# Seven 1000-row embedding lookups moved from indirect DMA to one-hot matmuls, with the transposes interleaved into the layer pipeline

A Trainium2 kernel in raw Bass, reviewed for correctness before it was run.

## The reference

~~~python
import numpy as np
import jax
import jax.numpy as jnp
def _softmax(x, axis=-1):
    return jax.nn.softmax(x, axis=axis)
def _gelu(x):
    return jax.nn.gelu(x, approximate=True)
def _silu(x):
    return jax.nn.silu(x)
def _sigmoid(x):
    return jax.nn.sigmoid(x)
def _layernorm(x, axis=-1, eps=1e-05):
    m = jnp.mean(x, axis=axis, keepdims=True)
    v = jnp.var(x, axis=axis, keepdims=True)
    return (x - m) / jnp.sqrt(v + eps)
def _scatter_add(tgt, idx, src, axis=0):
    return tgt.at[idx].add(src)
def _segment_sum(src, seg, n):
    return jax.ops.segment_sum(src, seg, n)
kernel_name = 'mk_dlrm_tower_d1_rec_r8_ef52c9'
def setup_inputs(seed: int=0):
    np.random.seed(seed)
    _w = jnp.asarray
    def _rec_inputs():
        import jax
        import jax.numpy as jnp
        _tk = jax.random.key(seed)
        ids = jnp.stack([jax.random.randint(jax.random.fold_in(_tk, 200 + f), (512,), 0, v, jnp.int32) for f, v in enumerate([1250, 12500, 12500, 1250, 125000, 12500, 1250, 1250, 1000, 1000, 1000, 12500, 1000, 12500, 12500, 12500, 1250, 1250, 12500, 1250, 1000, 1000, 1000, 1250, 1250, 1000])], axis=1)
        tbl_0 = 0.05 * jax.random.normal(jax.random.fold_in(_tk, 500 + 0), (1250, 128), jnp.float32)
        tbl_1 = 0.05 * jax.random.normal(jax.random.fold_in(_tk, 500 + 1), (12500, 128), jnp.float32)
        tbl_2 = 0.05 * jax.random.normal(jax.random.fold_in(_tk, 500 + 2), (12500, 128), jnp.float32)
        tbl_3 = 0.05 * jax.random.normal(jax.random.fold_in(_tk, 500 + 3), (1250, 128), jnp.float32)
        tbl_4 = 0.05 * jax.random.normal(jax.random.fold_in(_tk, 500 + 4), (125000, 128), jnp.float32)
        tbl_5 = 0.05 * jax.random.normal(jax.random.fold_in(_tk, 500 + 5), (12500, 128), jnp.float32)
        tbl_6 = 0.05 * jax.random.normal(jax.random.fold_in(_tk, 500 + 6), (1250, 128), jnp.float32)
        tbl_7 = 0.05 * jax.random.normal(jax.random.fold_in(_tk, 500 + 7), (1250, 128), jnp.float32)
        tbl_8 = 0.05 * jax.random.normal(jax.random.fold_in(_tk, 500 + 8), (1000, 128), jnp.float32)
        tbl_9 = 0.05 * jax.random.normal(jax.random.fold_in(_tk, 500 + 9), (1000, 128), jnp.float32)
        tbl_10 = 0.05 * jax.random.normal(jax.random.fold_in(_tk, 500 + 10), (1000, 128), jnp.float32)
        tbl_11 = 0.05 * jax.random.normal(jax.random.fold_in(_tk, 500 + 11), (12500, 128), jnp.float32)
        tbl_12 = 0.05 * jax.random.normal(jax.random.fold_in(_tk, 500 + 12), (1000, 128), jnp.float32)
        tbl_13 = 0.05 * jax.random.normal(jax.random.fold_in(_tk, 500 + 13), (12500, 128), jnp.float32)
        tbl_14 = 0.05 * jax.random.normal(jax.random.fold_in(_tk, 500 + 14), (12500, 128), jnp.float32)
        tbl_15 = 0.05 * jax.random.normal(jax.random.fold_in(_tk, 500 + 15), (12500, 128), jnp.float32)
        tbl_16 = 0.05 * jax.random.normal(jax.random.fold_in(_tk, 500 + 16), (1250, 128), jnp.float32)
        tbl_17 = 0.05 * jax.random.normal(jax.random.fold_in(_tk, 500 + 17), (1250, 128), jnp.float32)
        tbl_18 = 0.05 * jax.random.normal(jax.random.fold_in(_tk, 500 + 18), (12500, 128), jnp.float32)
        tbl_19 = 0.05 * jax.random.normal(jax.random.fold_in(_tk, 500 + 19), (1250, 128), jnp.float32)
        tbl_20 = 0.05 * jax.random.normal(jax.random.fold_in(_tk, 500 + 20), (1000, 128), jnp.float32)
        tbl_21 = 0.05 * jax.random.normal(jax.random.fold_in(_tk, 500 + 21), (1000, 128), jnp.float32)
        tbl_22 = 0.05 * jax.random.normal(jax.random.fold_in(_tk, 500 + 22), (1000, 128), jnp.float32)
        tbl_23 = 0.05 * jax.random.normal(jax.random.fold_in(_tk, 500 + 23), (1250, 128), jnp.float32)
        tbl_24 = 0.05 * jax.random.normal(jax.random.fold_in(_tk, 500 + 24), (1250, 128), jnp.float32)
        tbl_25 = 0.05 * jax.random.normal(jax.random.fold_in(_tk, 500 + 25), (1000, 128), jnp.float32)
        _rk = jax.random.fold_in(_tk, 7)
        r_dense_x = -0.000514642 + 1.00011 * jax.random.normal(jax.random.fold_in(_rk, 101), (512, 128), jnp.float32)
        W_top1 = 0.0456912 * jax.random.normal(jax.random.fold_in(_tk, 801), (479, 512), jnp.float32)
        W_top2 = 0.0441942 * jax.random.normal(jax.random.fold_in(_tk, 802), (512, 256), jnp.float32)
        W_top3 = 0.0625 * jax.random.normal(jax.random.fold_in(_tk, 803), (256, 1), jnp.float32)
        b_top1 = jnp.zeros((512,), jnp.float32)
        b_top2 = jnp.zeros((256,), jnp.float32)
        return (r_dense_x, ids, tbl_0, tbl_1, tbl_2, tbl_3, tbl_4, tbl_5, tbl_6, tbl_7, tbl_8, tbl_9, tbl_10, tbl_11, tbl_12, tbl_13, tbl_14, tbl_15, tbl_16, tbl_17, tbl_18, tbl_19, tbl_20, tbl_21, tbl_22, tbl_23, tbl_24, tbl_25, W_top1, b_top1, W_top2, b_top2, W_top3)
    r_dense_x, ids, tbl_0, tbl_1, tbl_2, tbl_3, tbl_4, tbl_5, tbl_6, tbl_7, tbl_8, tbl_9, tbl_10, tbl_11, tbl_12, tbl_13, tbl_14, tbl_15, tbl_16, tbl_17, tbl_18, tbl_19, tbl_20, tbl_21, tbl_22, tbl_23, tbl_24, tbl_25, W_top1, b_top1, W_top2, b_top2, W_top3 = _rec_inputs()
    def _L0_rec_setup():
        import jax, jax.numpy as jnp
        import numpy as np
        F = 26
        D = 128
        B = 2048
        _TRIU_I, _TRIU_J = np.triu_indices(F + 1, k=1)
        _TRIU_I = jnp.asarray(_TRIU_I)
        _TRIU_J = jnp.asarray(_TRIU_J)
        key = jax.random.key(seed)
        k1, k2 = jax.random.split(key)
        sparse_x = jax.random.normal(k1, (B, F, D), dtype=jnp.float32)
        dense_x = jax.random.normal(k2, (B, D), dtype=jnp.float32)
        return {'sparse_x': sparse_x, 'dense_x': dense_x}
    _L0_rec_all = _L0_rec_setup()
    _L0_rec_in = {k: v for k, v in _L0_rec_all.items() if k in ()}
    del _L0_rec_all
    return {'r_dense_x': r_dense_x, 'ids': ids, 'tbl_0': tbl_0, 'tbl_1': tbl_1, 'tbl_2': tbl_2, 'tbl_3': tbl_3, 'tbl_4': tbl_4, 'tbl_5': tbl_5, 'tbl_6': tbl_6, 'tbl_7': tbl_7, 'tbl_8': tbl_8, 'tbl_9': tbl_9, 'tbl_10': tbl_10, 'tbl_11': tbl_11, 'tbl_12': tbl_12, 'tbl_13': tbl_13, 'tbl_14': tbl_14, 'tbl_15': tbl_15, 'tbl_16': tbl_16, 'tbl_17': tbl_17, 'tbl_18': tbl_18, 'tbl_19': tbl_19, 'tbl_20': tbl_20, 'tbl_21': tbl_21, 'tbl_22': tbl_22, 'tbl_23': tbl_23, 'tbl_24': tbl_24, 'tbl_25': tbl_25, 'W_top1': W_top1, 'b_top1': b_top1, 'W_top2': W_top2, 'b_top2': b_top2, 'W_top3': W_top3}
def reference(r_dense_x, ids, tbl_0, tbl_1, tbl_2, tbl_3, tbl_4, tbl_5, tbl_6, tbl_7, tbl_8, tbl_9, tbl_10, tbl_11, tbl_12, tbl_13, tbl_14, tbl_15, tbl_16, tbl_17, tbl_18, tbl_19, tbl_20, tbl_21, tbl_22, tbl_23, tbl_24, tbl_25, W_top1, b_top1, W_top2, b_top2, W_top3):
    import jax
    import jax.numpy as jnp
    def _L0_rec_ref(sparse_x, dense_x):
        import jax, jax.numpy as jnp
        import numpy as np
        F = 26
        D = 128
        B = 2048
        _TRIU_I, _TRIU_J = np.triu_indices(F + 1, k=1)
        _TRIU_I = jnp.asarray(_TRIU_I)
        _TRIU_J = jnp.asarray(_TRIU_J)
        combined = jnp.concatenate([sparse_x, dense_x[:, None, :]], axis=1)
        interact = jnp.einsum('bfd,bgd->bfg', combined, combined)
        return interact[:, _TRIU_I, _TRIU_J]
    e = jnp.stack([tbl_0[ids[:, 0]], tbl_1[ids[:, 1]], tbl_2[ids[:, 2]], tbl_3[ids[:, 3]], tbl_4[ids[:, 4]], tbl_5[ids[:, 5]], tbl_6[ids[:, 6]], tbl_7[ids[:, 7]], tbl_8[ids[:, 8]], tbl_9[ids[:, 9]], tbl_10[ids[:, 10]], tbl_11[ids[:, 11]], tbl_12[ids[:, 12]], tbl_13[ids[:, 13]], tbl_14[ids[:, 14]], tbl_15[ids[:, 15]], tbl_16[ids[:, 16]], tbl_17[ids[:, 17]], tbl_18[ids[:, 18]], tbl_19[ids[:, 19]], tbl_20[ids[:, 20]], tbl_21[ids[:, 21]], tbl_22[ids[:, 22]], tbl_23[ids[:, 23]], tbl_24[ids[:, 24]], tbl_25[ids[:, 25]]], axis=1)
    z = _L0_rec_ref(e, r_dense_x)
    z = z.reshape(z.shape[0], -1)
    h = jnp.concatenate([z, r_dense_x], axis=1)
    h = jnp.maximum(h @ W_top1 + b_top1, 0.0)
    h = jnp.maximum(h @ W_top2 + b_top2, 0.0)
    y = h @ W_top3
    return y
_drawn_inputs = setup_inputs
def setup_inputs(seed=0):
    import zlib
    import numpy as np
    out = dict(_drawn_inputs(seed))
    spreads = {'b_top1': (0.0, 0.1), 'b_top2': (0.0, 0.1)}
    factors = {}
    for name, (base, spread) in spreads.items():
        noise = np.random.default_rng([zlib.crc32(name.encode()), seed]).standard_normal(out[name].shape)
        drawn = base * np.exp(spread * noise) if base else spread * noise
        out[name] = jnp.asarray(drawn.astype(out[name].dtype))
    for name, factor in factors.items():
        out[name] = (out[name] * factor).astype(out[name].dtype)
    return out
~~~

## The kernel before

This version passed the check below.

~~~python
from contextlib import ExitStack
import concourse.bass as bass
from concourse import mybir
F32 = mybir.dt.float32
I32 = mybir.dt.int32
ALU = mybir.AluOpType
ACT = mybir.ActivationFunctionType
P = 128
D = 128
BATCH = 512
TABLES = 26
VECTORS = TABLES + 1
DENSE = TABLES
TILES = BATCH // P
QUADS = 4
ROWS = P // QUADS
PER = 7
COLS = QUADS * PER
GROUP = QUADS
GROUPS = P // GROUP
BANK = 512
GPB = BANK // (GROUP * COLS)
UNIT_BANKS = 2
GPU = GPB * UNIT_BANKS
UNITS = GROUPS // GPU
CHUNK = BANK // P
CHUNKS = -(-VECTORS // CHUNK)
H1, H2 = 512, 256
N1, N2 = H1 // P, H2 // P
def pair_row(i, j):
    i, j = min(i, j), max(i, j)
    return i * VECTORS - i * (i + 1) // 2 + j - i - 1
def build(nc, r_dense_x, ids, tables, w1_pairs, w1_dense, w2, w3, b1, b2, out):
    with ExitStack() as ctx:
        def sb(name, shape, dt=F32):
            return ctx.enter_context(nc.sbuf_tensor(name, shape, dt))
        def psum(name, shape):
            return ctx.enter_context(nc.psum_tensor(name, shape, F32))
        def sem(name):
            return ctx.enter_context(nc.semaphore(name))
        ids_sb = sb("ids_sb", [P, TILES, TABLES], I32)
        rows = sb("rows", [P, TILES, VECTORS, D])
        xt = sb("xt", [P, BATCH, ROWS])
        z = sb("z", [P, TILES, PER, P])
        w1p_sb = sb("w1p_sb", [P, PER, H1])
        w1d_sb = sb("w1d_sb", [P, H1])
        w2_sb = sb("w2_sb", [P, N1, H2])
        w3_sb = sb("w3_sb", [P, N2])
        b1_sb = sb("b1_sb", [P, N1])
        b2_sb = sb("b2_sb", [P, N2])
        h1 = sb("h1", [P, 2, N1, P])
        h2 = sb("h2", [P, 2, N2, P])
        y = sb("y", [1, BATCH])
        ident = sb("ident", [P, P])
        ps_t = psum("ps_t", [P, 2, BANK])
        ps_g = psum("ps_g", [P, 2, UNIT_BANKS, BANK])
        ps_m = psum("ps_m", [P, 2, BANK])
        ids_landed = sem("ids_landed")
        dense_landed = sem("dense_landed")
        w1_landed = sem("w1_landed")
        w23_landed = sem("w23_landed")
        biases_landed = sem("biases_landed")
        rows_landed = [[sem(f"rows_landed_{t}_{c}") for c in range(CHUNKS)] for t in range(TILES)]
        ident_zeroed = sem("ident_zeroed")
        ident_ready = sem("ident_ready")
        pads_zeroed = sem("pads_zeroed")
        transposed = sem("transposed")
        xt_dve = sem("xt_dve")
        xt_act = sem("xt_act")
        gram_done = sem("gram_done")
        z_dve = sem("z_dve")
        z_act = sem("z_act")
        l1_done = sem("l1_done")
        h1_dve = sem("h1_dve")
        h1_act = sem("h1_act")
        l2_done = sem("l2_done")
        h2_act = sem("h2_act")
        l3_done = sem("l3_done")
        y_dve = sem("y_dve")
        y_stored = sem("y_stored")
        def chunk_slots(c):
            return range(c * CHUNK, min((c + 1) * CHUNK, VECTORS))
        def chunks_before(t, parity):
            return len([k for k in range(t * CHUNKS) if k % 2 == parity])
        def move_chunk(copy, k):
            t, c = divmod(k, CHUNKS)
            s = chunk_slots(c)
            src = ps_t[:, k % 2, 0:len(s) * P].rearrange("d (s b) -> d b s", b=P)
            return copy(xt[:, t * P:(t + 1) * P, s.start:s.stop], src)
        def move_gram(copy, n, quads):
            t, u = divmod(n, UNITS)
            for q in quads:
                for r in range(QUADS):
                    src = ps_g[ROWS * q:ROWS * (q + 1), n % 2, :, 0:GPB * GROUP * COLS].rearrange(
                        "p k (g m) -> p k g m", g=GPB)[:, :, :, q * COLS + r * PER:q * COLS + (r + 1) * PER]
                    lo = q * GROUPS + u * GPU
                    dst = z[ROWS * r:ROWS * (r + 1), t, :, lo:lo + GPU].rearrange("p c (k g) -> p k g c", k=UNIT_BANKS)
                    last = copy(dst, src)
            return last
        block = ctx.enter_context(nc.Block())
        @block.sync
        def _(sp):
            sp.dma_start(ids_sb[:], ids.rearrange("(t p) f -> p t f", p=P)).then_inc(ids_landed, 16)
            sp.dma_start(rows[:, :, DENSE, :], r_dense_x.rearrange("(t p) d -> p t d", p=P)).then_inc(dense_landed, 16)
            sp.dma_start(w1d_sb[:], w1_dense).then_inc(w1_landed, 16)
            sp.dma_start(w1p_sb[:], w1_pairs).then_inc(w1_landed, 16)
            sp.dma_start(w2_sb[:], w2.rearrange("(k p) n -> p k n", p=P)).then_inc(w23_landed, 16)
            sp.dma_start(w3_sb[:], w3).then_inc(w23_landed, 16)
            sp.dma_start(b1_sb[:], b1).then_inc(biases_landed, 16)
            sp.dma_start(b2_sb[:], b2).then_inc(biases_landed, 16)
            sp.wait_ge(y_dve, TILES)
            sp.dma_start(out, y[:]).then_inc(y_stored, 16)
            sp.wait_ge(y_stored, 16)
        @block.gpsimd
        def _(pool):
            pool.memset(ident[:], 0.0).then_inc(ident_zeroed, 1)
            pool.wait_ge(ident_zeroed, 1)
            pool.affine_select(out=ident[:], in_=ident[:], compare_op=ALU.not_equal, fill=1.0, base=0,
                               pattern=[[-1, P]], channel_multiplier=1).then_inc(ident_ready, 1)
            pool.wait_ge(ids_landed, 16)
            for t in range(TILES):
                for c in range(CHUNKS):
                    for f in chunk_slots(c):
                        if f != DENSE:
                            pool.indirect_dma_start(
                                out=rows[:, t, f, :], out_offset=None, in_=tables[f],
                                in_offset=bass.IndirectOffsetOnAxis(ap=ids_sb[:, t, f:f + 1], axis=0),
                            ).then_inc(rows_landed[t][c], 16)
        @block.tensor
        def _(pe):
            pe.wait_ge(ident_ready, 1)
            for t in range(TILES):
                for c in range(CHUNKS):
                    k = t * CHUNKS + c
                    s = chunk_slots(c)
                    pe.wait_ge(rows_landed[t][c], 16 * len([f for f in s if f != DENSE]))
                    if DENSE in s:
                        pe.wait_ge(dense_landed, 16)
                    if k >= 2:
                        pe.wait_ge(xt_act if k % 2 else xt_dve, k // 2)
                    for i, f in enumerate(s):
                        last = pe.transpose(ps_t[:, k % 2, i * P:(i + 1) * P], rows[:, t, f, :], ident[:])
                    last.then_inc(transposed, 1)
                pe.wait_ge(pads_zeroed, 1)
                pe.wait_ge(xt_dve, chunks_before(t + 1, 0))
                pe.wait_ge(xt_act, chunks_before(t + 1, 1))
                for u in range(UNITS):
                    n = t * UNITS + u
                    if n >= 2:
                        pe.wait_ge(z_dve, n - 1)
                        pe.wait_ge(z_act, n - 1)
                    for g in range(GPU):
                        b = t * P + (u * GPU + g) * GROUP
                        at = (g % GPB) * GROUP * COLS
                        last = pe.matmul(ps_g[:, n % 2, g // GPB, at:at + GROUP * COLS],
                                         xt[:, b:b + GROUP, :], xt[:, b:b + GROUP, 0:COLS], start=True, stop=True)
                    last.then_inc(gram_done, 1)
                if t == 0:
                    pe.wait_ge(w1_landed, 32)
                if t >= 1:
                    pe.wait_ge(h2_act, t)
                    pe.wait_ge(y_dve, t)
                pe.wait_ge(z_dve, (t + 1) * UNITS)
                pe.wait_ge(z_act, (t + 1) * UNITS)
                dense = xt[:, t * P:(t + 1) * P, DENSE].rearrange("d (g q) -> d q g", q=GROUP)
                for n in range(N1):
                    dst = ps_m[:, n // 2, (n % 2) * P:(n % 2 + 1) * P]
                    pe.matmul(dst, w1d_sb[:, n * P:(n + 1) * P], dense, start=True, stop=False)
                    for c in range(PER):
                        last = pe.matmul(dst, w1p_sb[:, c, n * P:(n + 1) * P], z[:, t, c, :],
                                         start=False, stop=(c == PER - 1))
                    if n % 2:
                        last.then_inc(l1_done, 1)
                if t == 0:
                    pe.wait_ge(w23_landed, 32)
                pe.wait_ge(h1_dve, t + 1)
                pe.wait_ge(h1_act, t + 1)
                for m in range(N2):
                    for n in range(N1):
                        last = pe.matmul(ps_m[:, 0, m * P:(m + 1) * P], w2_sb[:, n, m * P:(m + 1) * P],
                                         h1[:, t % 2, n, :], start=(n == 0), stop=(n == N1 - 1))
                last.then_inc(l2_done, 1)
                pe.wait_ge(h2_act, t + 1)
                for m in range(N2):
                    last = pe.matmul(ps_m[0:1, 1, 0:P], w3_sb[:, m:m + 1], h2[:, t % 2, m, :],
                                     start=(m == 0), stop=(m == N2 - 1))
                last.then_inc(l3_done, 1)
        @block.vector
        def _(dve):
            dve.memset(xt[:, :, VECTORS:ROWS], 0.0).then_inc(pads_zeroed, 1)
            for t in range(TILES):
                for k in range(t * CHUNKS, (t + 1) * CHUNKS):
                    if k % 2 == 0:
                        dve.wait_ge(transposed, k + 1)
                        move_chunk(dve.tensor_copy, k).then_inc(xt_dve, 1)
                for n in range(t * UNITS, (t + 1) * UNITS):
                    dve.wait_ge(gram_done, n + 1)
                    move_gram(dve.tensor_copy, n, (0, 1)).then_inc(z_dve, 1)
                if t == 0:
                    dve.wait_ge(biases_landed, 32)
                dve.wait_ge(l1_done, 2 * t + 1)
                for n in range(N1 // 2):
                    last = dve.tensor_scalar(h1[:, t % 2, n, :], ps_m[:, 0, n * P:(n + 1) * P],
                                             b1_sb[:, n:n + 1], 0.0, ALU.add, ALU.max)
                last.then_inc(h1_dve, 1)
                dve.wait_ge(l3_done, t + 1)
                dve.tensor_copy(y[0:1, t * P:(t + 1) * P].rearrange("p (g q) -> p q g", q=GROUP),
                                ps_m[0:1, 1, 0:P].rearrange("p (q g) -> p q g", q=GROUP)).then_inc(y_dve, 1)
        @block.scalar
        def _(act):
            for t in range(TILES):
                for k in range(t * CHUNKS, (t + 1) * CHUNKS):
                    if k % 2 == 1:
                        act.wait_ge(transposed, k + 1)
                        move_chunk(act.copy, k).then_inc(xt_act, 1)
                for n in range(t * UNITS, (t + 1) * UNITS):
                    act.wait_ge(gram_done, n + 1)
                    move_gram(act.copy, n, (2, 3)).then_inc(z_act, 1)
                if t == 0:
                    act.wait_ge(biases_landed, 32)
                act.wait_ge(l1_done, 2 * t + 2)
                for n in range(N1 // 2, N1):
                    last = act.activation(h1[:, t % 2, n, :], ps_m[:, 1, (n % 2) * P:(n % 2 + 1) * P],
                                          ACT.Relu, bias=b1_sb[:, n:n + 1])
                last.then_inc(h1_act, 1)
                act.wait_ge(l2_done, t + 1)
                for m in range(N2):
                    last = act.activation(h2[:, t % 2, m, :], ps_m[:, 0, m * P:(m + 1) * P],
                                          ACT.Relu, bias=b2_sb[:, m:m + 1])
                last.then_inc(h2_act, 1)
def kernel(**inputs):
    import numpy as np
    import concourse.bacc as bacc
    from concourse.bass_utils import run_bass_kernel_spmd
    w1 = np.asarray(inputs["W_top1"])
    pairs = VECTORS * (VECTORS - 1) // 2
    w1_pairs = np.zeros((P, PER, H1), w1.dtype)
    for column in range(VECTORS):
        for i in range(column + 1, VECTORS):
            w1_pairs[ROWS * (column // PER) + i, column % PER] = w1[pair_row(column, i)]
    arrays = {
        "r_dense_x": np.asarray(inputs["r_dense_x"]),
        "ids": np.asarray(inputs["ids"]),
        **{f"tbl_{f}": np.asarray(inputs[f"tbl_{f}"]) for f in range(TABLES)},
        "w1_pairs": w1_pairs,
        "w1_dense": w1[pairs:],
        "w2": np.asarray(inputs["W_top2"]),
        "w3": np.asarray(inputs["W_top3"]).reshape(N2, P).T,
        "b1": np.asarray(inputs["b_top1"]).reshape(N1, P).T,
        "b2": np.asarray(inputs["b_top2"]).reshape(N2, P).T,
    }
    arrays = {f"{name}_dram": np.ascontiguousarray(a) for name, a in arrays.items()}
    nc = bacc.Bacc("TRN2", target_bir_lowering=False, num_devices=1)
    aps = {name: nc.dram_tensor(name, a.shape, mybir.dt.from_np(a.dtype), kind="ExternalInput").ap()
           for name, a in arrays.items()}
    out = nc.dram_tensor("out_dram", (1, BATCH), F32, kind="ExternalOutput").ap()
    build(nc, aps["r_dense_x_dram"], aps["ids_dram"], [aps[f"tbl_{f}_dram"] for f in range(TABLES)],
          aps["w1_pairs_dram"], aps["w1_dense_dram"], aps["w2_dram"], aps["w3_dram"],
          aps["b1_dram"], aps["b2_dram"], out)
    result = run_bass_kernel_spmd(nc, [arrays], core_ids=[0])
    return result.results[0]["out_dram"].reshape(BATCH, 1)
~~~

## The change

Seven of the tables with exactly 1000 rows are no longer gathered by indirect DMA. Each is loaded whole as a [125, 8·128] tile and split into a float32r high part and a residual. It is then multiplied on TensorE by a one-hot matrix built from the ids, which delivers the embeddings already transposed into `xt`. The other 19 tables keep the gather. From chunk 7 on, their transposes now run between the gram, layer 1 and layer 2 steps of the previous tile, and `z` shrinks to two buffers.

~~~diff
--- before.py
+++ after.py
@@ -1,17 +1,26 @@
 from contextlib import ExitStack
 import concourse.bass as bass
 from concourse import mybir
 F32 = mybir.dt.float32
+F32R = mybir.dt.float32r
 I32 = mybir.dt.int32
 ALU = mybir.AluOpType
 ACT = mybir.ActivationFunctionType
 P = 128
 D = 128
 BATCH = 512
 TABLES = 26
 VECTORS = TABLES + 1
-DENSE = TABLES
+HOT_ROWS = 1000
+HOT = 7
+HOT_CHUNKS = 8
+HOT_P = HOT_ROWS // HOT_CHUNKS
+HOT_DVE = 5
+HOT_ACT = HOT_CHUNKS - HOT_DVE
+HOT_ORDER = (0, 1, 5, 2, 3, 6, 4, 7)
+GATHERED = TABLES - HOT
+DENSE = GATHERED
 TILES = BATCH // P
 QUADS = 4
 ROWS = P // QUADS
 PER = 7
@@ -23,26 +32,38 @@
 UNIT_BANKS = 2
 GPU = GPB * UNIT_BANKS
 UNITS = GROUPS // GPU
 CHUNK = BANK // P
-CHUNKS = -(-VECTORS // CHUNK)
+CHUNKS = -(-(GATHERED + 1) // CHUNK)
 H1, H2 = 512, 256
 N1, N2 = H1 // P, H2 // P
 def pair_row(i, j):
     i, j = min(i, j), max(i, j)
     return i * VECTORS - i * (i + 1) // 2 + j - i - 1
-def build(nc, r_dense_x, ids, tables, w1_pairs, w1_dense, w2, w3, b1, b2, out):
+def slot_tables(row_counts):
+    hot = [f for f, rows in enumerate(row_counts) if rows == HOT_ROWS][:HOT]
+    return [f for f in range(TABLES) if f not in hot], hot
+def build(nc, r_dense_x, ids, hot_ids, codes, gathered_tables, hot_tables, w1_pairs, w1_dense, w2, w3, b1, b2, out):
     with ExitStack() as ctx:
         def sb(name, shape, dt=F32):
             return ctx.enter_context(nc.sbuf_tensor(name, shape, dt))
         def psum(name, shape):
             return ctx.enter_context(nc.psum_tensor(name, shape, F32))
         def sem(name):
             return ctx.enter_context(nc.semaphore(name))
-        ids_sb = sb("ids_sb", [P, TILES, TABLES], I32)
-        rows = sb("rows", [P, TILES, VECTORS, D])
+        ids_sb = sb("ids_sb", [P, TILES, GATHERED], I32)
+        hot_ids_sb = sb("hot_ids_sb", [HOT, BATCH], I32)
+        hot_ids_r = sb("hot_ids_r", [HOT, BATCH], F32R)
+        select = sb("select", [HOT, HOT, HOT_P], F32R)
+        codes_sb = sb("codes_sb", [HOT_P, 2, HOT_CHUNKS])
+        table = sb("table", [HOT_P, 2, HOT_CHUNKS * D])
+        hi = sb("hi", [HOT_P, 2, HOT_CHUNKS * D], F32R)
+        lo = sb("lo", [HOT_P, 2, HOT_CHUNKS * D], F32R)
+        onehot = sb("onehot", [HOT_P, 2, HOT_CHUNKS, BATCH], F32R)
+        distance = sb("distance", [HOT_P, HOT_ACT, BATCH])
+        rows = sb("rows", [P, TILES, GATHERED + 1, D])
         xt = sb("xt", [P, BATCH, ROWS])
-        z = sb("z", [P, TILES, PER, P])
+        z = sb("z", [P, 2, PER, P])
         w1p_sb = sb("w1p_sb", [P, PER, H1])
         w1d_sb = sb("w1d_sb", [P, H1])
         w2_sb = sb("w2_sb", [P, N1, H2])
         w3_sb = sb("w3_sb", [P, N2])
@@ -55,8 +76,21 @@
         ps_t = psum("ps_t", [P, 2, BANK])
         ps_g = psum("ps_g", [P, 2, UNIT_BANKS, BANK])
         ps_m = psum("ps_m", [P, 2, BANK])
         ids_landed = sem("ids_landed")
+        hot_ids_landed = sem("hot_ids_landed")
+        codes_landed = sem("codes_landed")
+        table_landed = [sem(f"table_landed_{i}") for i in range(2)]
+        hot_ids_ready = sem("hot_ids_ready")
+        select_ready = sem("select_ready")
+        hi_ready = sem("hi_ready")
+        lo_ready = sem("lo_ready")
+        ids_spread = sem("ids_spread")
+        hot_dve = sem("hot_dve")
+        hot_act = sem("hot_act")
+        distances = sem("distances")
+        looked_up = sem("looked_up")
+        xt_hot = sem("xt_hot")
         dense_landed = sem("dense_landed")
         w1_landed = sem("w1_landed")
         w23_landed = sem("w23_landed")
         biases_landed = sem("biases_landed")
@@ -78,9 +112,9 @@
         l3_done = sem("l3_done")
         y_dve = sem("y_dve")
         y_stored = sem("y_stored")
         def chunk_slots(c):
-            return range(c * CHUNK, min((c + 1) * CHUNK, VECTORS))
+            return range(c * CHUNK, min((c + 1) * CHUNK, GATHERED + 1))
         def chunks_before(t, parity):
             return len([k for k in range(t * CHUNKS) if k % 2 == parity])
         def move_chunk(copy, k):
             t, c = divmod(k, CHUNKS)
@@ -93,16 +127,31 @@
                 for r in range(QUADS):
                     src = ps_g[ROWS * q:ROWS * (q + 1), n % 2, :, 0:GPB * GROUP * COLS].rearrange(
                         "p k (g m) -> p k g m", g=GPB)[:, :, :, q * COLS + r * PER:q * COLS + (r + 1) * PER]
                     lo = q * GROUPS + u * GPU
-                    dst = z[ROWS * r:ROWS * (r + 1), t, :, lo:lo + GPU].rearrange("p c (k g) -> p k g c", k=UNIT_BANKS)
+                    dst = z[ROWS * r:ROWS * (r + 1), t % 2, :, lo:lo + GPU].rearrange("p c (k g) -> p k g c", k=UNIT_BANKS)
                     last = copy(dst, src)
             return last
+        def transposes_after(t, step):
+            chunks = [k for k in range((t + 1) * CHUNKS, min((t + 2) * CHUNKS, TILES * CHUNKS)) if k >= HOT]
+            cut = {"gram": (None, -2), "layer 1": (-2, -1), "layer 2": (-1, None)}[step]
+            return chunks[slice(*cut)]
         block = ctx.enter_context(nc.Block())
         @block.sync
         def _(sp):
-            sp.dma_start(ids_sb[:], ids.rearrange("(t p) f -> p t f", p=P)).then_inc(ids_landed, 16)
+            def load_table(i):
+                src = hot_tables[i].rearrange("(p c) d -> p (c d)", c=HOT_CHUNKS)
+                if i >= 2:
+                    sp.wait_ge(lo_ready, i - 1)
+                whole = HOT_P // 16 * 16
+                sp.dma_start(table[0:whole, i % 2, :], src[0:whole]).then_inc(table_landed[i % 2], 16)
+                sp.dma_start(table[whole:HOT_P, i % 2, :], src[whole:HOT_P]).then_inc(table_landed[i % 2], 16)
+            sp.dma_start(hot_ids_sb[:], hot_ids).then_inc(hot_ids_landed, 16)
+            load_table(0)
+            load_table(1)
             sp.dma_start(rows[:, :, DENSE, :], r_dense_x.rearrange("(t p) d -> p t d", p=P)).then_inc(dense_landed, 16)
+            for i in range(2, HOT):
+                load_table(i)
             sp.dma_start(w1d_sb[:], w1_dense).then_inc(w1_landed, 16)
             sp.dma_start(w1p_sb[:], w1_pairs).then_inc(w1_landed, 16)
             sp.dma_start(w2_sb[:], w2.rearrange("(k p) n -> p k n", p=P)).then_inc(w23_landed, 16)
             sp.dma_start(w3_sb[:], w3).then_inc(w23_landed, 16)
@@ -122,27 +171,56 @@
                 for c in range(CHUNKS):
                     for f in chunk_slots(c):
                         if f != DENSE:
                             pool.indirect_dma_start(
-                                out=rows[:, t, f, :], out_offset=None, in_=tables[f],
+                                out=rows[:, t, f, :], out_offset=None, in_=gathered_tables[f],
                                 in_offset=bass.IndirectOffsetOnAxis(ap=ids_sb[:, t, f:f + 1], axis=0),
                             ).then_inc(rows_landed[t][c], 16)
         @block.tensor
         def _(pe):
+            def spread_ids(i):
+                for e in range(2):
+                    last = pe.matmul(ps_g[0:HOT_P, e, i % 2, :], select[:, i, :], hot_ids_r[:], start=True, stop=True)
+                last.then_inc(ids_spread, 1)
+            def look_up(i):
+                pe.wait_ge(hi_ready, i + 1)
+                pe.wait_ge(lo_ready, i + 1)
+                if i >= 2:
+                    pe.wait_ge(xt_hot, i - 1)
+                for c in HOT_ORDER:
+                    if c < HOT_DVE:
+                        pe.wait_ge(hot_dve, i * HOT_DVE + c + 1)
+                    else:
+                        pe.wait_ge(hot_act, i * HOT_ACT + c - HOT_DVE + 1)
+                    for half in (hi, lo):
+                        last = pe.matmul(ps_m[:, i % 2, :], half[:, i % 2, c * D:(c + 1) * D], onehot[:, i % 2, c, :],
+                                         start=(c == HOT_ORDER[0] and half is hi),
+                                         stop=(c == HOT_ORDER[-1] and half is lo))
+                last.then_inc(looked_up, 1)
+            def transpose_chunk(k):
+                t, c = divmod(k, CHUNKS)
+                s = chunk_slots(c)
+                pe.wait_ge(rows_landed[t][c], 16 * len([f for f in s if f != DENSE]))
+                if DENSE in s:
+                    pe.wait_ge(dense_landed, 16)
+                if k >= 2:
+                    pe.wait_ge(xt_act if k % 2 else xt_dve, k // 2)
+                for i, f in enumerate(s):
+                    last = pe.transpose(ps_t[:, k % 2, i * P:(i + 1) * P], rows[:, t, f, :], ident[:])
+                last.then_inc(transposed, 1)
+            pe.wait_ge(hot_ids_ready, 1)
+            pe.wait_ge(select_ready, 1)
+            spread_ids(0)
+            spread_ids(1)
             pe.wait_ge(ident_ready, 1)
+            for i in range(HOT):
+                look_up(i)
+                if i + 2 < HOT:
+                    spread_ids(i + 2)
+                transpose_chunk(i)
             for t in range(TILES):
-                for c in range(CHUNKS):
-                    k = t * CHUNKS + c
-                    s = chunk_slots(c)
-                    pe.wait_ge(rows_landed[t][c], 16 * len([f for f in s if f != DENSE]))
-                    if DENSE in s:
-                        pe.wait_ge(dense_landed, 16)
-                    if k >= 2:
-                        pe.wait_ge(xt_act if k % 2 else xt_dve, k // 2)
-                    for i, f in enumerate(s):
-                        last = pe.transpose(ps_t[:, k % 2, i * P:(i + 1) * P], rows[:, t, f, :], ident[:])
-                    last.then_inc(transposed, 1)
-                pe.wait_ge(pads_zeroed, 1)
+                pe.wait_ge(pads_zeroed, 1 + t // 2)
+                pe.wait_ge(xt_hot, HOT)
                 pe.wait_ge(xt_dve, chunks_before(t + 1, 0))
                 pe.wait_ge(xt_act, chunks_before(t + 1, 1))
                 for u in range(UNITS):
                     n = t * UNITS + u
@@ -154,8 +232,10 @@
                         at = (g % GPB) * GROUP * COLS
                         last = pe.matmul(ps_g[:, n % 2, g // GPB, at:at + GROUP * COLS],
                                          xt[:, b:b + GROUP, :], xt[:, b:b + GROUP, 0:COLS], start=True, stop=True)
                     last.then_inc(gram_done, 1)
+                for k in transposes_after(t, "gram"):
+                    transpose_chunk(k)
                 if t == 0:
                     pe.wait_ge(w1_landed, 32)
                 if t >= 1:
                     pe.wait_ge(h2_act, t)
@@ -166,12 +246,14 @@
                 for n in range(N1):
                     dst = ps_m[:, n // 2, (n % 2) * P:(n % 2 + 1) * P]
                     pe.matmul(dst, w1d_sb[:, n * P:(n + 1) * P], dense, start=True, stop=False)
                     for c in range(PER):
-                        last = pe.matmul(dst, w1p_sb[:, c, n * P:(n + 1) * P], z[:, t, c, :],
+                        last = pe.matmul(dst, w1p_sb[:, c, n * P:(n + 1) * P], z[:, t % 2, c, :],
                                          start=False, stop=(c == PER - 1))
                     if n % 2:
                         last.then_inc(l1_done, 1)
+                for k in transposes_after(t, "layer 1"):
+                    transpose_chunk(k)
                 if t == 0:
                     pe.wait_ge(w23_landed, 32)
                 pe.wait_ge(h1_dve, t + 1)
                 pe.wait_ge(h1_act, t + 1)
@@ -179,69 +261,144 @@
                     for n in range(N1):
                         last = pe.matmul(ps_m[:, 0, m * P:(m + 1) * P], w2_sb[:, n, m * P:(m + 1) * P],
                                          h1[:, t % 2, n, :], start=(n == 0), stop=(n == N1 - 1))
                 last.then_inc(l2_done, 1)
+                for k in transposes_after(t, "layer 2"):
+                    transpose_chunk(k)
                 pe.wait_ge(h2_act, t + 1)
                 for m in range(N2):
                     last = pe.matmul(ps_m[0:1, 1, 0:P], w3_sb[:, m:m + 1], h2[:, t % 2, m, :],
                                      start=(m == 0), stop=(m == N2 - 1))
                 last.then_inc(l3_done, 1)
         @block.vector
         def _(dve):
-            dve.memset(xt[:, :, VECTORS:ROWS], 0.0).then_inc(pads_zeroed, 1)
-            for t in range(TILES):
-                for k in range(t * CHUNKS, (t + 1) * CHUNKS):
+            def move_chunks(chunks):
+                for k in chunks:
                     if k % 2 == 0:
                         dve.wait_ge(transposed, k + 1)
                         move_chunk(dve.tensor_copy, k).then_inc(xt_dve, 1)
+            def cut_lo(i):
+                dve.wait_ge(hi_ready, i + 1)
+                if i >= 2:
+                    dve.wait_ge(looked_up, i - 1)
+                dve.tensor_tensor(lo[:, i % 2, :], table[:, i % 2, :], hi[:, i % 2, :].bitcast(F32),
+                                  ALU.subtract).then_inc(lo_ready, 1)
+            half = BATCH // 2
+            dve.memset(xt[:, 0:half, VECTORS:ROWS], 0.0).then_inc(pads_zeroed, 1)
+            dve.wait_ge(ident_ready, 1)
+            dve.tensor_copy(select[:], ident[0:HOT, 0:HOT, None].broadcast_to([HOT, HOT, HOT_P])).then_inc(select_ready, 1)
+            dve.wait_ge(hot_ids_landed, 16)
+            dve.tensor_copy(hot_ids_r[:], hot_ids_sb[:]).then_inc(hot_ids_ready, 1)
+            dve.wait_ge(codes_landed, 16)
+            for i in range(HOT):
+                dve.wait_ge(ids_spread, i + 1)
+                if i >= 2:
+                    dve.wait_ge(looked_up, i - 1)
+                for c in range(HOT_DVE):
+                    if i == 0 and c == 2:
+                        cut_lo(0)
+                    dve.tensor_scalar(onehot[:, i % 2, c, :], ps_g[0:HOT_P, 0, i % 2, :], codes_sb[:, 0, c:c + 1],
+                                      None, ALU.is_equal).then_inc(hot_dve, 1)
+                if i + 1 < HOT:
+                    cut_lo(i + 1)
+                move_chunks(range(i - 1, i) if i else ())
+            dve.memset(xt[:, half:BATCH, VECTORS:ROWS], 0.0).then_inc(pads_zeroed, 1)
+            move_chunks(range(HOT - 1, HOT))
+            for t in range(TILES):
                 for n in range(t * UNITS, (t + 1) * UNITS):
                     dve.wait_ge(gram_done, n + 1)
                     move_gram(dve.tensor_copy, n, (0, 1)).then_inc(z_dve, 1)
+                move_chunks(transposes_after(t, "gram"))
                 if t == 0:
                     dve.wait_ge(biases_landed, 32)
                 dve.wait_ge(l1_done, 2 * t + 1)
                 for n in range(N1 // 2):
                     last = dve.tensor_scalar(h1[:, t % 2, n, :], ps_m[:, 0, n * P:(n + 1) * P],
                                              b1_sb[:, n:n + 1], 0.0, ALU.add, ALU.max)
                 last.then_inc(h1_dve, 1)
+                move_chunks(transposes_after(t, "layer 1"))
+                move_chunks(transposes_after(t, "layer 2"))
                 dve.wait_ge(l3_done, t + 1)
                 dve.tensor_copy(y[0:1, t * P:(t + 1) * P].rearrange("p (g q) -> p q g", q=GROUP),
                                 ps_m[0:1, 1, 0:P].rearrange("p (q g) -> p q g", q=GROUP)).then_inc(y_dve, 1)
         @block.scalar
         def _(act):
-            for t in range(TILES):
-                for k in range(t * CHUNKS, (t + 1) * CHUNKS):
+            def move_chunks(chunks):
+                for k in chunks:
                     if k % 2 == 1:
                         act.wait_ge(transposed, k + 1)
                         move_chunk(act.copy, k).then_inc(xt_act, 1)
+            def cut_hi(i):
+                act.wait_ge(table_landed[i % 2], 32 * (i // 2 + 1))
+                if i >= 2:
+                    act.wait_ge(looked_up, i - 1)
+                act.copy(hi[:, i % 2, :], table[:, i % 2, :]).then_inc(hi_ready, 1)
+            def move_hot(i):
+                act.wait_ge(looked_up, i + 1)
+                act.copy(xt[:, :, DENSE + 1 + i], ps_m[:, i % 2, :]).then_inc(xt_hot, 1)
+            act.dma_start(ids_sb[:], ids).then_inc(ids_landed, 16)
+            act.dma_start(codes_sb[:], codes).then_inc(codes_landed, 16)
+            cut_hi(0)
+            act.wait_ge(codes_landed, 16)
+            for i in range(HOT):
+                act.wait_ge(ids_spread, i + 1)
+                if i >= 2:
+                    act.wait_ge(looked_up, i - 1)
+                for c in range(HOT_ACT):
+                    act.activation(distance[:, c, :], ps_g[0:HOT_P, 1, i % 2, :], ACT.Abs,
+                                   bias=codes_sb[:, 1, HOT_DVE + c:HOT_DVE + c + 1]).then_inc(distances, 1)
+                    if c >= 1:
+                        act.wait_ge(distances, i * HOT_ACT + c)
+                        act.activation(onehot[:, i % 2, HOT_DVE + c - 1, :], distance[:, c - 1, :], ACT.Relu,
+                                       scale=-1.0, bias=1.0).then_inc(hot_act, 1)
+                act.wait_ge(distances, (i + 1) * HOT_ACT)
+                act.activation(onehot[:, i % 2, HOT_CHUNKS - 1, :], distance[:, HOT_ACT - 1, :], ACT.Relu,
+                               scale=-1.0, bias=1.0).then_inc(hot_act, 1)
+                if i >= 1:
+                    move_hot(i - 1)
+                if i + 1 < HOT:
+                    cut_hi(i + 1)
+                move_chunks(range(i - 1, i) if i else ())
+            move_hot(HOT - 1)
+            move_chunks(range(HOT - 1, HOT))
+            for t in range(TILES):
                 for n in range(t * UNITS, (t + 1) * UNITS):
                     act.wait_ge(gram_done, n + 1)
                     move_gram(act.copy, n, (2, 3)).then_inc(z_act, 1)
+                move_chunks(transposes_after(t, "gram"))
                 if t == 0:
                     act.wait_ge(biases_landed, 32)
                 act.wait_ge(l1_done, 2 * t + 2)
                 for n in range(N1 // 2, N1):
                     last = act.activation(h1[:, t % 2, n, :], ps_m[:, 1, (n % 2) * P:(n % 2 + 1) * P],
                                           ACT.Relu, bias=b1_sb[:, n:n + 1])
                 last.then_inc(h1_act, 1)
+                move_chunks(transposes_after(t, "layer 1"))
                 act.wait_ge(l2_done, t + 1)
                 for m in range(N2):
                     last = act.activation(h2[:, t % 2, m, :], ps_m[:, 0, m * P:(m + 1) * P],
                                           ACT.Relu, bias=b2_sb[:, m:m + 1])
                 last.then_inc(h2_act, 1)
+                move_chunks(transposes_after(t, "layer 2"))
 def kernel(**inputs):
     import numpy as np
     import concourse.bacc as bacc
     from concourse.bass_utils import run_bass_kernel_spmd
+    gathered, hot = slot_tables([inputs[f"tbl_{f}"].shape[0] for f in range(TABLES)])
+    vector_of_slot = gathered + [TABLES] + hot
+    ids = np.asarray(inputs["ids"])
     w1 = np.asarray(inputs["W_top1"])
     pairs = VECTORS * (VECTORS - 1) // 2
     w1_pairs = np.zeros((P, PER, H1), w1.dtype)
     for column in range(VECTORS):
         for i in range(column + 1, VECTORS):
-            w1_pairs[ROWS * (column // PER) + i, column % PER] = w1[pair_row(column, i)]
+            w1_pairs[ROWS * (column // PER) + i, column % PER] = w1[pair_row(vector_of_slot[column], vector_of_slot[i])]
+    row_numbers = np.arange(HOT_ROWS, dtype=np.float32).reshape(HOT_P, HOT_CHUNKS)
     arrays = {
         "r_dense_x": np.asarray(inputs["r_dense_x"]),
-        "ids": np.asarray(inputs["ids"]),
+        "ids": ids[:, gathered].reshape(TILES, P, GATHERED).transpose(1, 0, 2),
+        "hot_ids": ids[:, hot].T,
+        "codes": np.stack([row_numbers, -row_numbers], axis=1),
         **{f"tbl_{f}": np.asarray(inputs[f"tbl_{f}"]) for f in range(TABLES)},
         "w1_pairs": w1_pairs,
         "w1_dense": w1[pairs:],
         "w2": np.asarray(inputs["W_top2"]),
@@ -253,9 +410,10 @@
     nc = bacc.Bacc("TRN2", target_bir_lowering=False, num_devices=1)
     aps = {name: nc.dram_tensor(name, a.shape, mybir.dt.from_np(a.dtype), kind="ExternalInput").ap()
            for name, a in arrays.items()}
     out = nc.dram_tensor("out_dram", (1, BATCH), F32, kind="ExternalOutput").ap()
-    build(nc, aps["r_dense_x_dram"], aps["ids_dram"], [aps[f"tbl_{f}_dram"] for f in range(TABLES)],
+    build(nc, aps["r_dense_x_dram"], aps["ids_dram"], aps["hot_ids_dram"], aps["codes_dram"],
+          [aps[f"tbl_{f}_dram"] for f in gathered], [aps[f"tbl_{f}_dram"] for f in hot],
           aps["w1_pairs_dram"], aps["w1_dense_dram"], aps["w2_dram"], aps["w3_dram"],
           aps["b1_dram"], aps["b2_dram"], out)
     result = run_bass_kernel_spmd(nc, [arrays], core_ids=[0])
     return result.results[0]["out_dram"].reshape(BATCH, 1)
~~~

## The check

The check is the build for the chip, then a run in the instruction-level simulator with its race detector on. The run must end, and the outputs must be finite and agree with the reference within bounds. The ways it can end:

A. it passes
B. a data race: two accesses to the same memory (SBUF, PSUM or DRAM) that nothing orders, a PSUM bank conflict among them
C. a semaphore race: a wait that different increments can meet, or an increment or clear that is not ordered with a wait and can change what the wait sees
D. deadlock or hang: instructions wait on each other for ever, whether the build finds the cycle, the simulator stops, or the run times out
E. NaN or inf turns up in an output or on the way
F. wrong values: finite, but they differ from the reference by more than the check allows
G. a read of memory that was never written or still holds another tile's data, or an access out of bounds
H. the build refuses the kernel: no space, an operand or instruction that the hardware rules do not allow, or a check of the builder such as low-precision accumulation
I. the chip stops the program with an error

## The review, before the run

**SBUF space (least trusted).** Every `sb(...)` tensor lives in one `ExitStack`, so all are live at once. A tensor with fewer than 128 partitions still takes its bytes on every partition. Bytes per partition:
- `ids_sb` 304, `hot_ids_sb` 2048, `hot_ids_r` 2048, `select` 7·125·4 = 3500, `codes_sb` 64: 7964.
- `table`, `hi`, `lo` at 8192 each: 32540.
- `onehot` 2·8·512·4 = 32768: 65308. `distance` 3·512·4 = 6144: 71452.
- `rows` 4·20·128·4 = 40960: 112412. `xt` 65536: 177948. `z` 7168: 185116.
- `w1p_sb` 14336, `w1d_sb` 2048, `w2_sb` 4096, `w3_sb`/`b1_sb`/`b2_sb` 32: 205628.
- `h1` 4096, `h2` 2048: 211772. `y` 2048: 213820. `ident` 512: 214332.

The Trainium skill, page "SBUF — State Buffer", gives 224 KiB per partition, of which about 208 KiB (212992 bytes) remains after the 16 KiB DMA-descriptor scratch. This kernel issues gathers from the Pool queue, so it needs that scratch. The sum exceeds the budget by 1340 bytes, and `y = sb("y", [1, BATCH])` is the first tensor past the line. The old version needed 164800. Halving `z` saved 7168, which is not quite enough. Only a smaller reserve than stated would let this fit.

**PSUM.** `ps_t`, `ps_g` and `ps_m` fill all eight banks, as before. `spread_ids(i + 2)` reuses `ps_g[:, e, i % 2]` after `look_up(i)` has waited for `hot_dve` 5(i+1) and `hot_act` 3(i+1), so both readers are finished. DVE and ACT read different banks. `look_up(i)` waits `xt_hot >= i - 1` before reusing its `ps_m` bank, and layer 1 follows `xt_hot >= HOT`. Safe.

**Table, hi, lo, onehot.** `load_table(i)` waits `lo_ready >= i - 1`, and `cut_lo` follows `hi_ready`, so both readers of the slot are done. `cut_hi`, `cut_lo` and both one-hot writers wait `looked_up >= i - 1`. Each table slot gets 32 increments per load, matching `32 * (i // 2 + 1)`, and the next load cannot start early. Safe.

**`distance`.** It has one buffer. The read after write is covered by `distances`. In trip 1, Abs overwrites what trip 0's Relu read with no completion wait between them. Both run on the in-order ACT queue, so only a detector that flags same-engine write-after-read would object.

**`z` with two buffers.** Before tile t is written, DVE has passed `l3_done >= t - 1` and ACT has passed `l1_done` for t−2. The layer 1 reads of t−2 are therefore finished. Safe.

**Transposes and deadlock.** Chunks 0–6 run in the hot loop; then 7 | 8 | 9, 10–12 | 13 | 14, 15–17 | 18 | 19 run in ascending order, so `transposed >= k + 1` holds its meaning. The `k // 2` waits match the moves; for example chunk 19 needs nine odd moves and chunk 17 is the ninth. DVE trip k+1 needs PE only through `transpose_chunk(k)`, which needs moves from trip k−1. No cycle found.

**Pads.** `1 + t // 2` matches the two half memsets: tiles 0 and 1, then 2 and 3.

**Indices.** The 19 gathered slots, dense at 19 and hot at 20–26 agree with `vector_of_slot`. `pair_row` sorts its arguments. Row p·8+c matches both `codes` and the table view. All five-chunk bounds hold.

**Numerics.** Ids below 1000 are small integers, Abs then Relu(1−d) gives exact 0 or 1, and high plus residual recovers nearly full fp32. The low risks are the float32r operand rules with 125 stationary columns and the constant `bias=1.0`; either would also be a build refusal.

Chances: A 27%, B 8%, C 1%, D 2%, E 1%, F 3%, G 1%, H 56%, I 1%.

Forecast: H.

## The result

The version was refused by the build.

~~~text
AssertionError: ran out of SBUF while allocating tensor y (dt.float32[1, 512]); need 2048B, have 960B (base=228384, top=229344)
  line 414, in kernel: build(nc, aps["r_dense_x_dram"], aps["ids_dram"], aps["hot_ids_dram"], aps["codes_dram"],
  line 74, in build: y = sb("y", [1, BATCH])
  line 48, in sb: return ctx.enter_context(nc.sbuf_tensor(name, shape, dt))
~~~

## The repair

A later version passed the same check. Against the failing version:

~~~diff
--- before.py
+++ after.py
@@ -69,8 +69,8 @@
         w3_sb = sb("w3_sb", [P, N2])
         b1_sb = sb("b1_sb", [P, N1])
         b2_sb = sb("b2_sb", [P, N2])
-        h1 = sb("h1", [P, 2, N1, P])
-        h2 = sb("h2", [P, 2, N2, P])
+        h1 = sb("h1", [P, N1, P])
+        h2 = sb("h2", [P, N2, P])
         y = sb("y", [1, BATCH])
         ident = sb("ident", [P, P])
         ps_t = psum("ps_t", [P, 2, BANK])
@@ -260,13 +260,13 @@
                 for m in range(N2):
                     for n in range(N1):
                         last = pe.matmul(ps_m[:, 0, m * P:(m + 1) * P], w2_sb[:, n, m * P:(m + 1) * P],
-                                         h1[:, t % 2, n, :], start=(n == 0), stop=(n == N1 - 1))
+                                         h1[:, n, :], start=(n == 0), stop=(n == N1 - 1))
                 last.then_inc(l2_done, 1)
                 for k in transposes_after(t, "layer 2"):
                     transpose_chunk(k)
                 pe.wait_ge(h2_act, t + 1)
                 for m in range(N2):
-                    last = pe.matmul(ps_m[0:1, 1, 0:P], w3_sb[:, m:m + 1], h2[:, t % 2, m, :],
+                    last = pe.matmul(ps_m[0:1, 1, 0:P], w3_sb[:, m:m + 1], h2[:, m, :],
                                      start=(m == 0), stop=(m == N2 - 1))
                 last.then_inc(l3_done, 1)
         @block.vector
@@ -312,7 +312,7 @@
                     dve.wait_ge(biases_landed, 32)
                 dve.wait_ge(l1_done, 2 * t + 1)
                 for n in range(N1 // 2):
-                    last = dve.tensor_scalar(h1[:, t % 2, n, :], ps_m[:, 0, n * P:(n + 1) * P],
+                    last = dve.tensor_scalar(h1[:, n, :], ps_m[:, 0, n * P:(n + 1) * P],
                                              b1_sb[:, n:n + 1], 0.0, ALU.add, ALU.max)
                 last.then_inc(h1_dve, 1)
                 move_chunks(transposes_after(t, "layer 1"))
@@ -343,6 +343,8 @@
                 act.wait_ge(ids_spread, i + 1)
                 if i >= 2:
                     act.wait_ge(looked_up, i - 1)
+                if i >= 1:
+                    act.wait_ge(hot_act, i * HOT_ACT)
                 for c in range(HOT_ACT):
                     act.activation(distance[:, c, :], ps_g[0:HOT_P, 1, i % 2, :], ACT.Abs,
                                    bias=codes_sb[:, 1, HOT_DVE + c:HOT_DVE + c + 1]).then_inc(distances, 1)
@@ -369,13 +371,13 @@
                     act.wait_ge(biases_landed, 32)
                 act.wait_ge(l1_done, 2 * t + 2)
                 for n in range(N1 // 2, N1):
-                    last = act.activation(h1[:, t % 2, n, :], ps_m[:, 1, (n % 2) * P:(n % 2 + 1) * P],
+                    last = act.activation(h1[:, n, :], ps_m[:, 1, (n % 2) * P:(n % 2 + 1) * P],
                                           ACT.Relu, bias=b1_sb[:, n:n + 1])
                 last.then_inc(h1_act, 1)
                 move_chunks(transposes_after(t, "layer 1"))
                 act.wait_ge(l2_done, t + 1)
                 for m in range(N2):
-                    last = act.activation(h2[:, t % 2, m, :], ps_m[:, 0, m * P:(m + 1) * P],
+                    last = act.activation(h2[:, m, :], ps_m[:, 0, m * P:(m + 1) * P],
                                           ACT.Relu, bias=b2_sb[:, m:m + 1])
                 last.then_inc(h2_act, 1)
                 move_chunks(transposes_after(t, "layer 2"))
~~~

## Which parts matter

Each of these was run through the same check:

- only the part of the repair at lines 72 to 73 (from `h1 = sb("h1", [P, 2, N1, P])`) of the failing version: was refused by the build ("IndexError: too many indices for AP: access pattern is 3-dimensional, but 4 were indexed /   line 414, in kernel: build(nc, aps["r_dense_x_dram"], aps["ids_dram"], aps["hot_ids_dram"], aps["codes_dram"], /   line 178, in build: @block.tensor")
- the repair without its part at lines 263 to 263 (from `h1[:, t % 2, n, :], start=(n == 0), stop=(n == N1 - 1))`) of the failing version: was refused by the build ("IndexError: too many indices for AP: access pattern is 3-dimensional, but 4 were indexed /   line 416, in kernel: build(nc, aps["r_dense_x_dram"], aps["ids_dram"], aps["hot_ids_dram"], aps["codes_dram"], /   line 178, in build: @block.tensor")
- the repair without its part at lines 269 to 269 (from `last = pe.matmul(ps_m[0:1, 1, 0:P], w3_sb[:, m:m + 1], h2[:, t % 2, m,`) of the failing version: was refused by the build ("IndexError: too many indices for AP: access pattern is 3-dimensional, but 4 were indexed /   line 416, in kernel: build(nc, aps["r_dense_x_dram"], aps["ids_dram"], aps["hot_ids_dram"], aps["codes_dram"], /   line 178, in build: @block.tensor")
- the repair without its part at lines 315 to 315 (from `last = dve.tensor_scalar(h1[:, t % 2, n, :], ps_m[:, 0, n * P:(n + 1) `) of the failing version: was refused by the build ("IndexError: too many indices for AP: access pattern is 3-dimensional, but 4 were indexed /   line 416, in kernel: build(nc, aps["r_dense_x_dram"], aps["ids_dram"], aps["hot_ids_dram"], aps["codes_dram"], /   line 272, in build: @block.vector")
- the repair without its part at lines 346 to 346 (from `for c in range(HOT_ACT):`) of the failing version: failed with a data race ("RaceCondition: Single-core race (core 0) / WRITE(distance) without proper synchronization with prior op READ(distance) which is Activation instruction #8, but this WRITE is only synchronized with Activation instructions through #7. / Prior Instruction I-1288 : ACT Activation wait:S[distances]>=2 out=[dt.float32r@onehot_set+3072:[[8192, 125], [1, 512]]] in=[dt.float32@distance_set+512:[[1536, 125], [1, 512]], 1, -1, 0] func=ActivationFunctionType.Relu  update:S[hot_act]++1")
- the repair without its part at lines 372 to 378 (from `last = act.activation(h1[:, t % 2, n, :], ps_m[:, 1, (n % 2) * P:(n % `) of the failing version: was refused by the build ("IndexError: too many indices for AP: access pattern is 3-dimensional, but 4 were indexed /   line 416, in kernel: build(nc, aps["r_dense_x_dram"], aps["ids_dram"], aps["hot_ids_dram"], aps["codes_dram"], /   line 323, in build: @block.scalar")

## Why

Every `sb(...)` tensor is entered on one `ExitStack`, so all stay allocated at once. The change adds `hot_ids_sb`, `hot_ids_r`, `select`, `codes_sb`, `table`, `hi`, `lo`, `onehot` and `distance`. That is 71148 bytes per partition. `HOT_P` = 125 partitions or `HOT` = 7 saves nothing, because the bytes are reserved on every partition. Against that, `rows` shrinks by 14336 bytes, `z` by 7168 and `ids_sb` by 112. The total goes from 164800 to 214332 bytes.

The tensors before `y` sum to 211772 bytes. The tool reports `base=228384` at that point, which is 16612 more: 16384 plus 228. The first term equals the 16 KiB descriptor scratch that the Trainium skill's page "SBUF — State Buffer" deducts. Rounding each tensor up to a multiple of 32 bytes would give 100 of the 228; the other 128 are not explained by anything shown. The reported top, 229344, is 32 bytes below 224 KiB. So 960 bytes remain and `y` needs 2048. `ident` needs 512 more, making the whole shortfall 1600 bytes.

The repair drops the factor 2 from `h1` (2048 bytes) and `h2` (1024 bytes). The 3072 bytes freed cover the 1600 and leave 1472. The run with only lines 72 to 73 decides this: the build got past every allocation and stopped inside `@block.tensor` with an `IndexError`. This cures the refusal for space, since the memory is really saved. By arithmetic, halving `h1` alone would fit and halving `h2` alone would not; neither was run.

The edits that remove `t % 2` at the uses are needed only because the tensors lost a dimension. Each run that left one such part out ended in that same `IndexError`.

One buffer is enough for `h1` and `h2`. Before layer 1 of tile t, TensorE already waits `pe.wait_ge(y_dve, t)`, which follows layer 3 of tile t−1. The writers of `h1` wait on that layer 1, and the writer of `h2` waits on the layer 2 after it. The passing run agrees.

The added lines `if i >= 1:` and `act.wait_ge(hot_act, i * HOT_ACT)` have nothing to do with space. They remove a second fault that the refusal hid. Without them the check reports a race on `distance`.

The prior operation in that message waits for `distances` >= 2, reads `distance` at element 512 and writes `onehot` at 3072, which is chunk 6. That is the Relu on `distance[:, 1, :]` in trip 0. ACT's instructions run: two DMA starts, the copy in `cut_hi(0)`, Abs 0, Abs 1, Relu 0, Abs 2, Relu 1, Relu 2. Relu 1 is the eighth.

The wait for `distances` >= 3 at the end of trip 0 covers everything through Abs 2, the seventh. Relu 0 comes before that, so Abs 0 of trip 1 is ordered after it. Abs 1 of trip 1 rewrites `distance[:, 1, :]` with nothing that proves Relu 1 finished. The new wait for `hot_act` >= 3 at the start of trip 1 supplies that, and `i * HOT_ACT` does the same for later trips.

## On a chip

The refusal reflects a real limit: the Trainium skill's "SBUF — State Buffer" page says trn2 backs 224 KiB (229376 bytes) per partition, and `y` placed at 228384 would end at 230432, in the unbacked part of the address space. For the race on `distance`, nothing shown settles whether ACT could overwrite data that its earlier Relu had yet to read.

## The review in hindsight

The review named the cause, the letter and the tensor. The deciding step was adding every tensor per partition and comparing "the 16 KiB DMA-descriptor scratch" limit of 212992 with 214332; it predicted `y` as the first tensor past the line. The real shortfall was 1600 bytes, against its 1340, because the allocator's base held 228 bytes more than the plain sum plus the scratch and its top stopped 32 bytes short.

There is one real flaw. On `distance` the review saw that Abs overwrites what the Relu read "with no completion wait between them", then set it aside: "only a detector that flags same-engine write-after-read would object". The check runs with a race detector on, and that detector does object once the space is found. The last wait of a trip on a semaphore that ACT itself increments is on `distances`, which counts the Abs writes. No ACT wait before the next trip's Abs 1 covers Relu 1 of that trip, which reads the same bytes and increments `hot_act`. Those two facts in the code gave grounds to call it a second fault rather than a remote case. The forecast of the first failure was unaffected.

## What to carry to other kernels

When a change adds whole-kernel buffers, sum the bytes of every live tensor on one partition, counting a short tensor at full cost, and compare with active SBUF minus the descriptor scratch. Allow a few hundred bytes for the allocator's own padding. When a scratch tile is rewritten by the engine that also reads it, find a wait that covers the last read (such as one on the semaphore the reader increments) or an explicit drain; a wait on the writer's semaphore can leave the last reads uncovered, and the race detector flags that even on one engine. A build refusal can hide a later fault, so keep tracing after the first one is found.
